# A change to a kernel

A Trainium2 kernel in Tile for eight cores. Each change is traced through the code before it is run; then its result is given, and at the end why.

## The inputs

From the reference program:

~~~python
kernel_name = 'mk_seq_postln_d1_jaxref_r8_0f6d5a'
~~~

The reference program's inputs, by name, type and shape, before any split over the cores:

~~~text
L0_attn_x: bfloat16 [2, 1024, 512]
L0_attn_Wq: bfloat16 [512, 512]
L0_attn_Wk: bfloat16 [512, 128]
L0_attn_Wv: bfloat16 [512, 128]
L0_attn_Wo: bfloat16 [512, 512]
L0_ffn_gate_w: bfloat16 [16, 512]
L0_ffn_w_gate_up: bfloat16 [16, 256, 512]
L0_ffn_w_down: bfloat16 [16, 512, 128]
L0_ffn_shared_w_gate_up: bfloat16 [1024, 512]
L0_ffn_shared_w_down: bfloat16 [512, 512]
~~~

## The kernel

This version passes the check below.

~~~python
import numpy as np
import ml_dtypes
from contextlib import ExitStack
import concourse.bass as bass
from concourse import mybir
BF = mybir.dt.bfloat16
F16 = mybir.dt.float16
F32 = mybir.dt.float32
E = mybir.EngineType
ACTF = mybir.ActivationFunctionType
ALU = mybir.AluOpType
PSUM = bass.MemoryType.PSUM
ALL = ("core_a", "core_b", "hbm")
GROUPS = [list(range(8))]
S = 1024
D = 512
EPS = 1e-5
def input_shard_spec():
    return {
        "L0_attn_x": ("core_a", None, None),
        "L0_ffn_w_gate_up": (ALL, None, None),
        "L0_ffn_w_down": (ALL, None, None),
        "L0_ffn_shared_w_gate_up": (ALL, None),
        "L0_ffn_shared_w_down": (ALL, None),
    }
def _tables():
    inv = 1.0 / 10000.0 ** (np.arange(0, 16, 2, dtype=np.float64) / 16)
    ang = np.arange(S, dtype=np.float64)[None, :] * inv[:, None]
    cos, sin = np.cos(ang), np.sin(ang)
    tab = np.zeros((32, S), np.float64)
    for d in range(16):
        tab[d] = cos[d // 2]
        tab[16 + d] = sin[d // 2] * (1.0 if d % 2 == 0 else -1.0)
    tab = np.tile(tab, (4, 1)).astype(np.float16)
    p = np.arange(128)[:, None]
    i = np.arange(32)[None, :]
    per = []
    for c in range(4):
        mask = (p <= 4 * i + c).astype(ml_dtypes.bfloat16).view(np.float16)
        per.append(np.concatenate([tab[:, 256 * c : 256 * c + 256], tab[:, c::4], mask], 1))
    ident = np.eye(128)
    perm = np.zeros((128, 128))
    for j in range(4):
        for d in range(16):
            perm[32 * j + d, 32 * j + d] = 1
            perm[32 * j + 16 + (d ^ 1), 32 * j + d] = 1
            perm[32 * j + (d ^ 1), 32 * j + 16 + d] = 1
            perm[32 * j + 16 + d, 32 * j + 16 + d] = 1
    cst = np.concatenate([ident, perm], 1).astype(ml_dtypes.bfloat16)
    return np.ascontiguousarray(np.stack(per)), cst
def kernel(tc, ins, outs):
    nc = tc.nc
    x, Wq, Wk, Wv, Wo = (ins["L0_attn_" + n] for n in ("x", "Wq", "Wk", "Wv", "Wo"))
    gate_w, wgu, wd, sgu, sd = (
        ins["L0_ffn_" + n] for n in ("gate_w", "w_gate_up", "w_down", "shared_w_gate_up", "shared_w_down")
    )
    out = outs[0]
    per, cst = _tables()
    per_d = nc.inline_tensor(per, name="per_c")
    cst_d = nc.inline_tensor(cst, name="cst_c")
    pid = nc.partition_id()
    c = pid % 4
    ab = pid // 4
    with ExitStack() as st:
        const = st.enter_context(tc.tile_pool(name="const", bufs=1))
        att = st.enter_context(tc.tile_pool(name="att", bufs=1))
        early = st.enter_context(tc.tile_pool(name="early", bufs=1))
        first_cm = tc.tile_pool(name="first", bufs=1, reuse_waits="tile")
        first = first_cm.__enter__()
        misc = st.enter_context(tc.tile_pool(name="misc", bufs=2, space=PSUM))
        ybank = st.enter_context(tc.tile_pool(name="ybank", bufs=1, space=PSUM))
        start_cm = tc.tile_pool(name="start", bufs=5, space=PSUM, reuse_waits="tile")
        startp = start_cm.__enter__()
        st.enter_context(tc.manual_schedule(engines={E.PE, E.Pool, E.DVE, E.Activation}))
        def mt(shape, dt=F32):
            return misc.tile(shape, dt, tag="m", name="m")
        def ps_tile(shape, dt=F32):
            return startp.tile(shape, dt, tag="p", name="p")
        kg = [const.tile([128, 8, 256], F16, name=f"kg{G}") for G in range(2)]
        vg = const.tile([128, 8, 256], F16, name="vg")
        gs = const.tile([128, 8, 768], BF, name="gs")
        ge = [const.tile([128, 8, 1536], BF, name=f"ge{e}") for e in range(2)]
        every = [const.tile([128, 8, D], BF, name="ev0")] + [
            const.tile([128, 8, D // 2], BF, name=f"ev{h}") for h in (1, 2)
        ]
        shared = [kg[0], vg, kg[1], gs, *ge, *every]
        cc = st.enter_context(
            tc.collective(replica_groups=GROUPS, shared_outs=[t[:] for t in shared], sems=9)
        )
        def allgather(n, src):
            dst = shared[n]
            inc = cc.remote_dma_broadcast_einops(
                dst[:], src, remote_sem=cc.sems[n], repeat="R p f -> S p R f"
            )
            cc.wait_inc(cc.sems[n], inc, acquire=[dst[:]])
        cs = const.tile([128, 256], BF, name="cs")
        nc.scalar.dma_start(out=cs[:], in_=cst_d[:, :])
        ident, perm = cs[:, 0:128], cs[:, 128:256]
        wk = first.tile([128, 4, 128], BF, name="wk")
        nc.scalar.dma_start(out=wk[:], in_=Wk[:, :].rearrange("(k p) n -> p k n", p=128))
        xk = first.tile([128, 2, D], BF, name="xk")
        nc.sync.dma_start(
            out=xk[:], in_=x[0, :, :].rearrange("(c b p) h -> c p b h", c=4, p=128)[bass.ds(c, 1)].squeeze(0)
        )
        wv = first.tile([128, 4, 128], BF, name="wv")
        nc.sync.dma_start(out=wv[:], in_=Wv[:, :].rearrange("(k p) n -> p k n", p=128))
        pc = const.tile([128, 544], F16, name="pc")
        nc.sync.dma_start(out=pc[:], in_=per_d[:, :, :][bass.ds(c, 1)].squeeze(0))
        tk, tq, mk = pc[:, 0:256], pc[:, 256:512], pc[:, 512:544].bitcast(BF)
        wq = first.tile([128, 4, 512], BF, name="wq")
        nc.sync.dma_start(out=wq[:], in_=Wq[:, :].rearrange("(k p) n -> p k n", p=128))
        xo = const.tile([128, 2, D], BF, name="xo")
        nc.sync.dma_start(
            out=xo[:], in_=x[0, :, :].rearrange("(t p c) h -> c p t h", c=4, p=128)[bass.ds(c, 1)].squeeze(0)
        )
        sgu_n = early.tile([128, D], BF, name="sgu_n")
        nc.sync.dma_start(out=sgu_n[:], in_=sgu[:, :])
        sd_n = early.tile([64, D], BF, name="sd_n")
        nc.sync.dma_start(out=sd_n[:], in_=sd[:, :])
        zz = const.tile([128, 512], BF, name="zz")
        nc.vector.memset(zz[:], 0.0)
        pw = const.tile([128, 1], F32, name="pw")
        nc.gpsimd.memset(pw[:], -0.5)
        vaug = const.tile([128, 8, 8, 32], F16, name="vaug")
        nc.gpsimd.memset(vaug[:], 1.0)
        KT = [att.tile([128, 4, S], F16, name=f"KT{G}") for G in range(2)]
        QT = [att.tile([128, 4, 256], F16, name=f"QT{G}") for G in range(2)]
        ptz = {off: att.tile([128, 16, 128], BF, name=f"ptz{off}") for off in (32, 64, 96)}
        for G in range(2):
            nc.vector.memset(KT[G][:].rearrange("p j k -> p (j k)").bitcast(F32), 0.0)
        for off in ptz:
            nc.gpsimd.memset(ptz[off][:, :, 0:off], 0.0)
        def spin(n, alloc=ps_tile, w=256):
            ps = alloc([128, 512])
            for _ in range(n):
                nc.tensor.matmul(ps[:, 0:w], zz[:, 0:128], zz[:, 0:w], start=True, stop=True)
        spin(9, w=512)
        wkd = first.tile([128, 32, 2, 16], BF, name="wkd")
        wqd = first.tile([128, 32, 2, 16, 4], BF, name="wqd")
        wkd_v = wkd[:].rearrange("p (k G j) s d -> p k G (j s d)", k=4, G=2)
        wqd_v = wqd[:].rearrange("p (k G j) s d e -> p k G e (j s d)", k=4, G=2)
        for s_, eng in ((0, nc.vector.tensor_copy), (1, nc.scalar.copy)):
            eng(wkd[:, :, s_, :], wk[:].rearrange("p k (g d) -> p (k g) d", d=16))
        wqd_g = wqd[:].rearrange("p (k G j) s d e -> p G s k j d e", k=4, G=2)
        wq_g = wq[:].rearrange("p k (G j e d) -> p G k j d e", G=2, j=4, e=4)
        def dup_q(eng, G, s_):
            for k in range(4):
                eng(wqd_g[:, G, s_, k], wq_g[:, G, k])
        def xposes(dst, src):
            for b, eng in ((0, nc.vector.tensor_copy), (1, nc.scalar.copy)):
                ps = ps_tile([128, 4, 128], BF)
                for k in range(4):
                    nc.tensor.transpose(ps[:, k, :], src[:, b, 128 * k : 128 * k + 128], ident)
                eng(dst[:, :, 128 * b : 128 * b + 128], ps[:])
        xkT = first.tile([128, 4, 256], BF, name="xkT")
        xposes(xkT, xk)
        spin(4)
        kab = first.tile([128, 2, 256], F16, name="kab")
        for G in range(2):
            ps = ps_tile([128, 256])
            for k in range(4):
                nc.tensor.matmul(ps[:], wkd_v[:, k, G], xkT[:, k, :], start=k == 0, stop=k == 3)
            nc.vector.tensor_mul(kab[:, G], ps[:], tk)
        psv = ps_tile([128, 2, 128])
        for b in range(2):
            for k in range(4):
                nc.tensor.matmul(
                    psv[:, b, :], xkT[:, k, 128 * b : 128 * b + 128], wv[:, k, :], start=k == 0, stop=k == 3
                )
        km = [first.tile([128, 256], F16, name=f"km{G}") for G in range(2)]
        vm = first.tile([128, 256], F16, name="vm")
        for G, eng in ((0, nc.vector.tensor_copy), (1, nc.scalar.copy)):
            ps = ps_tile([128, 256])
            nc.tensor.matmul(ps[:], perm, kab[:, G], start=True, stop=True)
            if G == 1:
                nc.scalar.copy(vm[:], psv[:].rearrange("p b n -> p (b n)"))
            eng(km[G][:], ps[:])
        allgather(0, km[0][:])
        allgather(1, vm[:])
        allgather(2, km[1][:])
        dup_q(nc.vector.tensor_copy, 0, 0)
        dup_q(nc.scalar.copy, 0, 1)
        xoT = first.tile([128, 4, 256], BF, name="xoT")
        spin(8)
        xposes(xoT, xo)
        dup_q(nc.vector.tensor_copy, 1, 0)
        dup_q(nc.scalar.copy, 1, 1)
        gu_n = early.tile([128, 4, D], BF, name="gu_n")
        nc.scalar.dma_start(out=gu_n[:], in_=wgu[:, :, :].rearrange("e (b p) h -> p (e b) h", p=128))
        wd_n = early.tile([128, 8, 128], BF, name="wd_n")
        nc.scalar.dma_start(out=wd_n[:], in_=wd[:, :, :].rearrange("e (b p) i -> p (e b) i", p=128))
        gw_n = early.tile([16, D], BF, name="gw_n")
        nc.scalar.dma_start(out=gw_n[:], in_=gate_w[:, :])
        wo = const.tile([128, 4, D], BF, name="wo")
        nc.scalar.dma_start(out=wo[:], in_=Wo[:, :].rearrange("(k p) n -> p k n", p=128))
        def keys(G, eng, js):
            src = kg[G][:].rearrange("p (a r) f -> p a r f", a=2)
            for j in js:
                rows = slice(32 * j, 32 * j + 32)
                eng(
                    KT[G][rows, j, :].rearrange("p (r t) -> p r t", r=4),
                    src[rows, bass.ds(ab, 1)].squeeze(1),
                )
        def queries(G, alloc):
            for e2 in range(2):
                ps = alloc([128, 2, 256])
                for e in range(2):
                    for k in range(4):
                        nc.tensor.matmul(
                            ps[:, e, :], wqd_v[:, k, G, 2 * e2 + e], xoT[:, k, :], start=k == 0, stop=k == 3
                        )
                    if e == 0:
                        yield
                nc.vector.tensor_mul(
                    QT[G][:, 2 * e2 : 2 * e2 + 2, :], ps[:], tq.unsqueeze(1).to_broadcast([128, 2, 256])
                )
                yield
        keys(0, nc.vector.tensor_copy, (0, 1))
        keys(0, nc.gpsimd.tensor_copy, (2,))
        keys(0, nc.scalar.copy, (3,))
        for _ in queries(0, ps_tile):
            pass
        vgb = vg[:].rearrange("p (a r) f -> p a r f", a=2)[:, bass.ds(ab, 1)].squeeze(1)
        vgb = vgb.rearrange("p r (b g d) -> p (r b) g d", b=2, g=8)
        nc.vector.tensor_copy(vaug[:, :, :, 0:16], vgb)
        idf = const.tile([128, 128], F32, name="idf")
        ident16 = const.tile([128, 128], F16, name="ident16")
        me = [early.tile([128, 1536], BF, name=f"me{e}") for e in range(2)]
        gT = const.tile([128, 4, 16], F32, name="gT")
        def expert_chunks():
            ms = early.tile([128, 768], BF, name="ms")
            ps = mt([128, 768], BF)
            for k in range(4):
                nc.tensor.transpose(ps[:, 128 * k : 128 * k + 128], sgu_n[:, 128 * k : 128 * k + 128], ident)
            for s in range(4):
                nc.tensor.transpose(
                    ps[:, 512 + 64 * s : 576 + 64 * s], sd_n[:, 128 * s : 128 * s + 128], ident[0:64, 0:64]
                )
            nc.vector.tensor_copy(ms[:], ps[:])
            allgather(3, ms[:])
            yield
            for e in range(2):
                ps = mt([128, 4, 2, 128], BF)
                for k in range(4):
                    for b in range(2):
                        nc.tensor.transpose(ps[:, k, b, :], gu_n[:, 2 * e + b, 128 * k : 128 * k + 128], ident)
                    if k == 1:
                        yield
                nc.vector.tensor_copy(me[e][:, 0:1024], ps[:].rearrange("p k b i -> p (k b i)"))
                yield
                ps = mt([128, 512], BF)
                for b in range(4):
                    nc.tensor.transpose(ps[:, 128 * b : 128 * b + 128], wd_n[:, 4 * e + b, :], ident)
                nc.vector.tensor_copy(me[e][:, 1024:1536], ps[:])
                allgather(4 + e, me[e][:])
                yield
            ps = mt([128, 4, 16], BF)
            for k in range(4):
                nc.tensor.transpose(ps[:, k, :], gw_n[:, 128 * k : 128 * k + 128], ident[0:16, 0:16])
            nc.vector.tensor_copy(gT[:], ps[:])
            nc.vector.tensor_copy(idf[:], ident)
            nc.vector.tensor_copy(ident16[:], ident)
            yield
        sgu_g = gs[:, :, 0:512].rearrange("p r (k i) -> p r k i", k=4)
        sd_g = gs[:, :, 512:768].rearrange("p r (s h) -> p s r h", s=4)
        gu_g = [g[:, :, 0:1024].rearrange("p r (k i) -> p r k i", k=4) for g in ge]
        wd_g = [g[:, :, 1024:1536] for g in ge]
        start_cm.__exit__(None, None, None)
        def units(half):
            if half == 0:
                return [(half, G, kbs) for G in range(2) for kbs in ((0,), (1,), (2, 3))]
            return [(half, G, kbs) for G in range(2) for kbs in ((0,), (1,), (2,), (3,), (4,), (5,), (6, 7))]
        on = [att.tile([128, 2, 16, 16], F16, name=f"on{h}") for h in range(2)]
        class Attn:
            def __init__(self, spool, pvpool):
                self.spool, self.pvpool, self.rowtile = spool, pvpool, False
                self.pts = {}
            @staticmethod
            def geom(u):
                half, G, kbs = u
                pos = 0
                for kb in kbs:
                    off = max(0, 32 * kb - 128 * half)
                    yield kb, off, 128 - off, 32 * kb >= 128 * half, pos
                    pos += 4 * (128 - off)
            def scores(self, u, jp):
                half, G, kbs = u
                sp = self.spool.tile([128, 2, 512], F32, name="sp")
                w = 0
                for kb, off, n, diag, pos in self.geom(u):
                    w = pos + 4 * n
                    for a in range(2):
                        j = 2 * jp + a
                        rows = slice(32 * j, 32 * j + 32) if self.rowtile else slice(0, 128)
                        nc.tensor.matmul(
                            sp[:, a, pos:w].rearrange("p (e n) -> p e n", e=4),
                            KT[G][rows, j, 128 * kb : 128 * kb + 128],
                            QT[G][rows, :, 128 * half + off : 128 * half + 128],
                            start=True,
                            stop=True,
                        )
                for kb, off, n, diag, pos in self.geom(u):
                    w = pos + 4 * n
                    if jp == 0:
                        self.pts[u, kb] = ptz[off] if off else att.tile([128, 16, 128], BF, name="pt", tag="pt", bufs=3)
                    nc.scalar.activation(
                        self.pts[u, kb][:, 8 * jp : 8 * jp + 8, off:128].rearrange("p (a e) n -> p a e n", a=2),
                        sp[:, :, pos:w].rearrange("p a (e n) -> p a e n", e=4),
                        ACTF.Exp,
                        scale=0.25,
                    )
            def values(self, u):
                half, G, kbs = u
                if kbs[0] == 0:
                    self.pv = self.pvpool.tile([128, 16, 32], F32, name="pv")
                last = kbs[-1] == (3 if half == 0 else 7)
                for kb, off, n, diag, pos in self.geom(u):
                    pt = self.pts[u, kb]
                    if diag:
                        d = pt[:, :, off : off + 32]
                        nc.vector.tensor_mul(d, d, mk.unsqueeze(1).to_broadcast([128, 16, 32]))
                    for j in range(4):
                        for e in range(4):
                            nc.tensor.matmul(
                                self.pv[:, 4 * j + e, 0:17],
                                pt[:, 4 * j + e, :],
                                vaug[:, kb, 4 * G + j, 0:17],
                                start=kb == 0 and j == 0 and e == 0,
                                stop=last and kb == kbs[-1] and j == 3 and e == 3,
                            )
                if last:
                    rs = att.tile([128, 16], F32, name="rs", bufs=2)
                    nc.vector.reciprocal(rs[:], self.pv[:, :, 16])
                    nc.vector.tensor_mul(
                        on[half][:, G], self.pv[:, :, 0:16], rs[:].unsqueeze(2).to_broadcast([128, 16, 16])
                    )
        def layernorm(dst, src, lo=0, hi=None):
            stt = work.tile([128, 6], F32, name="stt")
            nc.vector.bn_stats(stt[:], src)
            mv = work.tile([128, 2], F32, name="mv")
            nc.vector.bn_aggr(mv[:], stt[:])
            rstd = work.tile([128, 1], F32, name="rstd")
            nc.gpsimd.tensor_scalar_add(rstd[:], mv[:, 1:2], EPS)
            nc.gpsimd.tensor_tensor(rstd[:], rstd[:], pw[:], ALU.pow)
            def apply():
                for d, s in zip(dst, [src] if len(dst) == 1 else [src[:, 0:256], src[:, 256:512]]):
                    nc.vector.tensor_scalar(d, s, mv[:, 0:1], rstd[:], ALU.subtract, ALU.mult)
            return apply
        class Post:
            def __init__(self, half, alloc):
                self.half, self.alloc = half, alloc
            def flip(self):
                of = on[self.half][:].rearrange("p G h d -> p (G h d)")
                ps = self.alloc([128, 4, 128], F16)
                idh = ident16[:]
                for k in range(4):
                    nc.tensor.transpose(ps[:, k, :], of[:, 128 * k : 128 * k + 128], idh)
                oT = work.tile([128, 4, 128], F16, name="oT")
                nc.vector.tensor_copy(oT[:], ps[:])
                self.oT = oT
            def proj(self):
                ps = self.alloc([128, 512], F32)
                for k in range(4):
                    nc.tensor.matmul(ps[:], self.oT[:, k, :], wo[:, k, :], start=k == 0, stop=k == 3)
                r = work.tile([128, 512], F32, name="r", tag="r")
                nc.vector.tensor_add(r[:], ps[:], xo[:, self.half, :])
                self.x1 = work.tile([128, 512], F32, name="x1")
                self.ln = layernorm([self.x1[:]], r[:])
            def xT(self):
                self.ln()
                ps = self.alloc([128, 4, 128], F32)
                for k in range(4):
                    nc.tensor.transpose(ps[:, k, :], self.x1[:, 128 * k : 128 * k + 128], idf[:])
                self.x1T = work.tile([128, 4, 128], F16, name="x1T")
                x1Tf = self.x1Tf = work.tile([128, 4, 128], F32, name="x1Tf", bufs=1)
                nc.vector.tensor_copy(x1Tf[:], ps[:])
                nc.vector.tensor_copy(self.x1T[:], x1Tf[:])
            def route(self):
                lg = self.alloc([128, 16], F32)
                for k in range(4):
                    nc.tensor.matmul(lg[:], self.x1Tf[:, k, :], gT[:, k, :], start=k == 0, stop=k == 3)
                l = work.tile([128, 16], F32, name="l")
                nc.vector.tensor_copy(l[:], lg[:])
                m8 = work.tile([128, 8], F32, name="m8")
                nc.vector.max(m8[:], l[:])
                nm = work.tile([128, 1], F32, name="nm")
                nc.vector.tensor_scalar_mul(nm[:], m8[:, 0:1], -1.0)
                p = work.tile([128, 16], F32, name="p")
                nc.scalar.activation(p[:], l[:], ACTF.Exp, bias=nm[:])
                self.rt = l, m8, p
            def route2(self):
                l, m8, p = self.rt
                pm = work.tile([128, 16], F32, name="pm")
                den = work.tile([128, 1], F32, name="den")
                nc.vector.scalar_tensor_tensor(
                    pm[:], l[:], m8[:, 1:2], p[:], ALU.is_ge, ALU.mult, accum_out=den[:]
                )
                rd = work.tile([128, 1], F32, name="rd")
                nc.vector.reciprocal(rd[:], den[:])
                self.cb = work.tile([128, 16], BF, name="cb")
                nc.vector.tensor_scalar(self.cb[:], pm[:], rd[:], 0.5, ALU.mult, ALU.mult)
            def cT(self):
                ps = self.alloc([16, 128], BF)
                nc.tensor.transpose(ps[:], self.cb[:], ident)
                self.cbT = work.tile([16, 128], BF, name="cbT")
                nc.vector.tensor_copy(self.cbT[:], ps[:])
                self.cw = work.tile([128, 2, 8, 128], BF, name="cw")
            def cwb(self, q):
                ps = self.alloc([128, 4, 128], F32)
                for i in range(4):
                    e = 2 * (4 * (q % 2) + i) + q // 2
                    nc.tensor.matmul(ps[:, i, :], ident[0:16, e : e + 1].to_broadcast([16, 128]), self.cbT[:], start=True, stop=True)
                nc.vector.tensor_copy(self.cw[:, q // 2, 4 * (q % 2) : 4 * (q % 2) + 4, :], ps[:])
        class Ffn:
            def __init__(self, post, gpool, ypool):
                self.post, self.gpool, self.ypool = post, gpool, ypool
                self.gu = []
                self.deep = False
            def gate_up(self, batch, which, q):
                if q == 0:
                    self.gu = self.gu[:which] + [self.gpool()]
                dst = self.gu[which]
                for k in range(4):
                    if batch == 0:
                        lw = sgu_g[:, 4 * which + q, k, :]
                    else:
                        lw = gu_g[(batch - 1) // 2][:, 4 * ((batch - 1) % 2) + q, k, 128 * which : 128 * which + 128]
                    nc.tensor.matmul(
                        dst[:, 128 * q : 128 * q + 128], lw, self.post.x1T[:, k, :], start=k == 0, stop=k == 3
                    )
                if which == 1 and q == 1:
                    self.s2 = work.tile([128, 512], BF, name="s2")
                    nc.vector.scalar_tensor_tensor(self.s2[:], self.th[:], 1.0, self.gu[0], ALU.add, ALU.mult)
                if q < 3:
                    return
                if which == 0:
                    th = work.tile([128, 512], BF, name="th")
                    nc.scalar.activation(th[:], dst, ACTF.Tanh, scale=0.5)
                    self.th = th
                    return
                a = work.tile([128, 4, 128], BF, name="a")
                af = a[:].rearrange("p e t -> p (e t)")
                if batch == 0:
                    nc.vector.scalar_tensor_tensor(af, self.s2[:], 0.5, dst, ALU.mult, ALU.mult)
                else:
                    s3 = work.tile([128, 512], BF, name="s3")
                    nc.vector.tensor_mul(s3[:], self.s2[:], dst)
                    b = batch - 1
                    cwv = self.post.cw[:, b // 2, 4 * (b % 2) : 4 * (b % 2) + 4, :]
                    nc.vector.tensor_mul(af, s3[:], cwv.rearrange("p e t -> p (e t)"))
                self.a = a
            def down(self, batch, q, a):
                if batch == 0:
                    if q == 0:
                        self.y = self.ypool()
                    rhs = sd_g[:, q]
                else:
                    b = batch - 1
                    rhs = wd_g[b // 2][:, 4 * (b % 2) + q, :]
                nc.tensor.matmul(
                    self.y, a[:, q, :], rhs, start=batch == 0 and q == 0, stop=batch == 4 and q == 3
                )
            def chunks(self, p, router=True):
                side = [p.route, None, p.route2, p.cT, None] + [lambda q=q: p.cwb(q) for q in range(4)]
                if not router:
                    side = []
                prev = None
                for batch in range(6):
                    g = [("g", batch, 0, q) for q in range(4)] if batch < 5 else []
                    u = [("g", batch, 1, q) for q in range(4)] if batch < 5 else []
                    pa = prev
                    dn = [("d", batch - 1, q, pa) for q in range(4)] if pa is not None else []
                    ch = g + u + dn if self.deep else g + dn + u
                    for i, t in enumerate(ch):
                        if t[0] == "g":
                            self.gate_up(*t[1:])
                        else:
                            self.down(*t[1:])
                        if side and (batch, i) > (0, 0) and i < (8, 4, 0)[min(batch, 2)]:
                            f = side.pop(0)
                            if f:
                                f()
                        yield
                    prev = self.a
            def finish(self, pieces):
                r2 = work.tile([128, 512], F32, name="r2", tag="r")
                nc.vector.tensor_add(r2[:], self.y, self.post.x1[:])
                fin = work.tile([128, 512], BF, name="fin")
                w = 512 // len(pieces)
                parts = [fin[:, w * i : w * i + w] for i in range(len(pieces))]
                layernorm(parts, r2[:])()
                half = self.post.half
                for i, (n, part) in enumerate(zip(pieces, parts)):
                    allgather(n, part)
                for i, n in enumerate(pieces):
                    for b in range(2):
                        nc.sync.dma_start(
                            out=out[b, 512 * half : 512 * half + 512, w * i : w * i + w].rearrange(
                                "(p c) h -> p c h", c=4
                            ),
                            in_=shared[n][:, 4 * b : 4 * b + 4, :],
                        )
        def take(gen, n):
            for _ in range(n):
                if next(gen, "end") == "end":
                    return False
            return True
        def yalloc(shape, dt=F32):
            return ybank.tile(shape, dt, tag="y", name="y")
        post = [Post(0, mt), Post(1, None)]
        def ytile():
            return ybank.tile([128, 512], F32, tag="y", name="y")[:]
        fA = Ffn(post[0], lambda: mt([128, 512])[:], ytile)
        def filler_a():
            p = post[0]
            for st_ in (p.flip, p.proj, None, None, None, p.xT):
                if st_:
                    st_()
                else:
                    spin(3, mt)
                yield
            p.alloc = yalloc
            yield from fA.chunks(p)
        seq = units(0) + units(1)
        n_a = len(units(0))
        ex = expert_chunks()
        fill = filler_a()
        with tc.tile_pool(name="spool", bufs=2, space=PSUM, reuse_waits="tile") as spool, tc.tile_pool(
            name="pvpool", bufs=1, space=PSUM, reuse_waits="tile"
        ) as pvpool:
            at = Attn(spool, pvpool)
            at.scores(seq[0], 0)
            at.scores(seq[0], 1)
            q1 = queries(1, mt)
            take(q1, 2)
            at.scores(seq[1], 0)
            take(q1, 3)
            keys(1, nc.vector.tensor_copy, (0, 1))
            keys(1, nc.gpsimd.tensor_copy, (2, 3))
            first_cm.__exit__(None, None, None)
            work = st.enter_context(tc.tile_pool(name="work", bufs=2, reuse_waits="tile"))
            for i, u in enumerate(seq):
                if i + 1 < len(seq):
                    at.scores(seq[i + 1], 1)
                at.values(u)
                if i + 2 < len(seq):
                    at.scores(seq[i + 2], 0)
                if i < n_a - 1:
                    take(ex, 2)
                else:
                    take(fill, 2)
        with tc.tile_pool(name="xpool", bufs=5, space=PSUM, reuse_waits="tile") as xpool:
            def xt(shape, dt=F32):
                return xpool.tile(shape, dt, tag="x", name="x")
            p = post[1]
            p.alloc = xt
            fA.gpool, fA.deep = (lambda: xt([128, 512])[:]), True
            fB = Ffn(p, fA.gpool, ytile)
            fB.deep = True
            for f, n in (
                (p.flip, 2),
                (p.proj, 11),
                (p.xT, 4),
                (p.route, 5),
                (p.route2, 3),
                (p.cT, 2),
                (lambda: p.cwb(0), 2),
                (lambda: p.cwb(1), 2),
                (lambda: p.cwb(2), 2),
                (lambda: p.cwb(3), 0),
            ):
                f()
                take(fill, n)
            while take(fill, 1):
                pass
            gB = fB.chunks(p, router=False)
            take(gB, 8)
            fA.finish([6])
            for _ in gB:
                pass
            fB.finish([7, 8])
~~~

## The check

Each version is built for the chip and then run in the instruction-level simulator with its race detector on. The run must end, and the outputs must be finite and agree with the reference within bounds. A version can fail by a data race, a semaphore race, a deadlock, NaN or inf, wrong values, a read of memory that it has not written, or a refusal by the build. The simulator fills memory that was never written with NaN and refuses most reads of bytes that still belong to an earlier tile. Tile gives a tile its slot at its first write; tiles of one tag take their slots in the order in which the code first writes them, while other ready work may be reordered; a deadlock over slots is found when the kernel is built.

## Change 1, to the kernel above

~~~diff
--- before.py
+++ after.py
@@ -36,7 +36,7 @@
     i = np.arange(32)[None, :]
     per = []
     for c in range(4):
-        mask = (p <= 4 * i + c).astype(ml_dtypes.bfloat16).view(np.float16)
+        mask = np.where(p <= 4 * i + c, 0.0, -1e30).astype(ml_dtypes.bfloat16).view(np.float16)
         per.append(np.concatenate([tab[:, 256 * c : 256 * c + 256], tab[:, c::4], mask], 1))
     ident = np.eye(128)
     perm = np.zeros((128, 128))
@@ -273,7 +273,7 @@
         on = [att.tile([128, 2, 16, 16], F16, name=f"on{h}") for h in range(2)]
         class Attn:
             def __init__(self, spool, pvpool):
-                self.spool, self.pvpool, self.rowtile = spool, pvpool, False
+                self.spool, self.pvpool = spool, pvpool
                 self.pts = {}
             @staticmethod
             def geom(u):
@@ -286,19 +286,24 @@
             def scores(self, u, jp):
                 half, G, kbs = u
                 sp = self.spool.tile([128, 2, 512], F32, name="sp")
-                w = 0
-                for kb, off, n, diag, pos in self.geom(u):
-                    w = pos + 4 * n
-                    for a in range(2):
-                        j = 2 * jp + a
-                        rows = slice(32 * j, 32 * j + 32) if self.rowtile else slice(0, 128)
-                        nc.tensor.matmul(
-                            sp[:, a, pos:w].rearrange("p (e n) -> p e n", e=4),
-                            KT[G][rows, j, 128 * kb : 128 * kb + 128],
-                            QT[G][rows, :, 128 * half + off : 128 * half + 128],
-                            start=True,
-                            stop=True,
-                        )
+                def cols(a, pos, n):
+                    return sp[:, a, pos : pos + 4 * n].rearrange("p (e n) -> p e n", e=4)
+                blocks = list(self.geom(u))
+                for a in range(2):
+                    todo = [(kb, off, n, diag, pos, m) for m in (0, 1) for kb, off, n, diag, pos in blocks if diag or not m]
+                    for x_, (kb, off, n, diag, pos, m) in enumerate(todo):
+                        flags = dict(start=x_ == 0, stop=x_ == len(todo) - 1)
+                        if m:
+                            nc.tensor.matmul(
+                                cols(a, pos, n)[:, :, 0:32], ident, mk.unsqueeze(1).to_broadcast([128, 4, 32]), **flags
+                            )
+                        else:
+                            nc.tensor.matmul(
+                                cols(a, pos, n),
+                                KT[G][:, 2 * jp + a, 128 * kb : 128 * kb + 128],
+                                QT[G][:, :, 128 * half + off : 128 * half + 128],
+                                **flags,
+                            )
                 for kb, off, n, diag, pos in self.geom(u):
                     w = pos + 4 * n
                     if jp == 0:
@@ -316,9 +321,6 @@
                 last = kbs[-1] == (3 if half == 0 else 7)
                 for kb, off, n, diag, pos in self.geom(u):
                     pt = self.pts[u, kb]
-                    if diag:
-                        d = pt[:, :, off : off + 32]
-                        nc.vector.tensor_mul(d, d, mk.unsqueeze(1).to_broadcast([128, 16, 32]))
                     for j in range(4):
                         for e in range(4):
                             nc.tensor.matmul(
@@ -460,10 +462,7 @@
                 nc.tensor.matmul(
                     self.y, a[:, q, :], rhs, start=batch == 0 and q == 0, stop=batch == 4 and q == 3
                 )
-            def chunks(self, p, router=True):
-                side = [p.route, None, p.route2, p.cT, None] + [lambda q=q: p.cwb(q) for q in range(4)]
-                if not router:
-                    side = []
+            def chunks(self):
                 prev = None
                 for batch in range(6):
                     g = [("g", batch, 0, q) for q in range(4)] if batch < 5 else []
@@ -476,10 +475,6 @@
                             self.gate_up(*t[1:])
                         else:
                             self.down(*t[1:])
-                        if side and (batch, i) > (0, 0) and i < (8, 4, 0)[min(batch, 2)]:
-                            f = side.pop(0)
-                            if f:
-                                f()
                         yield
                     prev = self.a
             def finish(self, pieces):
@@ -511,20 +506,15 @@
         def ytile():
             return ybank.tile([128, 512], F32, tag="y", name="y")[:]
         fA = Ffn(post[0], lambda: mt([128, 512])[:], ytile)
-        def filler_a():
-            p = post[0]
-            for st_ in (p.flip, p.proj, None, None, None, p.xT):
-                if st_:
-                    st_()
-                else:
-                    spin(3, mt)
-                yield
-            p.alloc = yalloc
-            yield from fA.chunks(p)
+        pa = post[0]
+        def ffn_a():
+            pa.alloc = yalloc
+            fA.deep = True
+            yield from fA.chunks()
         seq = units(0) + units(1)
         n_a = len(units(0))
         ex = expert_chunks()
-        fill = filler_a()
+        fill = ffn_a()
         with tc.tile_pool(name="spool", bufs=2, space=PSUM, reuse_waits="tile") as spool, tc.tile_pool(
             name="pvpool", bufs=1, space=PSUM, reuse_waits="tile"
         ) as pvpool:
@@ -534,20 +524,33 @@
             q1 = queries(1, mt)
             take(q1, 2)
             at.scores(seq[1], 0)
-            take(q1, 3)
-            keys(1, nc.vector.tensor_copy, (0, 1))
-            keys(1, nc.gpsimd.tensor_copy, (2, 3))
-            first_cm.__exit__(None, None, None)
-            work = st.enter_context(tc.tile_pool(name="work", bufs=2, reuse_waits="tile"))
+            keys(1, nc.gpsimd.tensor_copy, range(4))
+            side = [pa.route, pa.route2, pa.cT] + [lambda q=q: pa.cwb(q) for q in range(4)]
             for i, u in enumerate(seq):
                 if i + 1 < len(seq):
                     at.scores(seq[i + 1], 1)
                 at.values(u)
                 if i + 2 < len(seq):
                     at.scores(seq[i + 2], 0)
-                if i < n_a - 1:
+                if i == 0:
+                    take(q1, 3)
+                    first_cm.__exit__(None, None, None)
+                    work = st.enter_context(tc.tile_pool(name="work", bufs=2, reuse_waits="tile"))
+                elif i <= 5:
+                    take(ex, (1, 2, 1, 0, 1)[i - 1])
+                elif i == 6:
+                    take(ex, 1)
+                    pa.flip()
+                elif i == 7:
+                    take(ex, 1)
+                    pa.proj()
+                elif i == 8:
                     take(ex, 2)
+                elif i == 9:
+                    pa.xT()
                 else:
+                    if i > 10 and side:
+                        side.pop(0)()
                     take(fill, 2)
         with tc.tile_pool(name="xpool", bufs=5, space=PSUM, reuse_waits="tile") as xpool:
             def xt(shape, dt=F32):
@@ -573,7 +576,7 @@
                 take(fill, n)
             while take(fill, 1):
                 pass
-            gB = fB.chunks(p, router=False)
+            gB = fB.chunks()
             take(gB, 8)
             fA.finish([6])
             for _ in gB:
~~~

### Trace

1. The diff, hunk by hunk.
 - `_tables`: mask values become 0 and -1e30, bf16 bits viewed as F16, in columns 512:544 of `pc`.
 - `Attn.__init__`: `rowtile` goes.
 - `scores`: per bank `a` of `sp` one start/stop group, with an added matmul of `ident` and `mk`.
 - `values`: the DVE mask multiply on `pt` goes.
 - `Ffn.chunks`: the `side` list goes, and the signature with it.
 - `filler_a` becomes `ffn_a`, with `fA.deep = True` at its start; flip, proj and xT leave the filler.
 - The loop over `seq`: `keys(1, ...)` all on gpsimd, `q1`, `first` exit and `work` opening move to i == 0, a new schedule for `ex`, flip, proj, xT, `side` and `fill`.
 - The tail: `gB = fB.chunks()`.

2. Mask bits. The bf16 pattern of -1e30 is 0xF14A. As F16 its exponent field is 28, neither inf nor NaN, and `np.concatenate` with F16 tables keeps the bits. `pc[:, 512:544].bitcast(BF)` gives them back. Scores become about -1e30, the activation takes 0.25 of that, and Exp gives 0. Everything stays finite.

3. Mask geometry. The matmul gives `ident.T @ mk`, thus row p, column i gets mk[p, i]; the other products are zeros. The output `cols(a, pos, n)[:, :, 0:32]` starts at query column 128*half+off, which is 32*kb on a diagonal block. The query is then 4*(32*kb+i)+c and the key 128*kb+p, so the condition p <= 4i+c is right. n is never below 32 (off at most 96). Both operands are BF in SBUF, and the moving one is 128 columns with a zero step. Values agree.

4. PSUM bits. Does one `start` per bank serve several blocks? Unit (0, G, (2, 3)): kb 2 has off 64, n 64, pos 0, columns 0:256; kb 3 has n 32, pos 256, columns 256:384. The todo order is kb2 scores (start), kb3 scores, kb2 mask, kb3 mask (stop). The Trainium skill's page on PSUM says that `first_mm` clears the bits of the whole 2 KiB bank and that a later matmul overwrites where the bit is clear and adds where it is set. So kb3 scores overwrite, and both masks add. `sp[:, a]` is 512 fp32, one bank, so a = 0 and a = 1 do not disturb each other. Unit (0, 0, (0,)): scores start, mask stop. Unit (1, 0, (2,)): off 0, diag false, one matmul with both flags. This closes.

5. Removed multiply. `values` now reads `pt` straight from the activation. The zero columns of `ptz[off]` come from the gpsimd memset, as earlier, and the masked entries are exact zeros from Exp. The `pt` tag has 3 buffers; after `values(i)` only i+1 and i+2 are live. This closes. `rowtile` was never set true, so its loss changes nothing.

6. `q1` and `first`. `queries` yields four times; `take(q1, 2)` before the loop, `take(q1, 3)` at i == 0 after `scores(seq[2], 0)`. The first G = 1 unit is seq[3], whose scores with jp 0 come at i = 1. `QT[1]` and `KT[1]` are written by then in program order. `wqd` and `xoT` are last used there, before `first_cm.__exit__`. `work` is opened at i == 0 and first used at i = 6. The `keys` copies are SBUF to SBUF, legal for gpsimd.

7. The single `ybank` slot. len(seq) is 6 + 14 = 20. `fill` gives 2 chunks per trip from i = 10, and its first `next` sets `pa.alloc = yalloc`. `side` has 7 items, popped at i = 11 to 17: route, route2, cT, cwb 0 to 3. Deep order puts batch 0 in chunks 1–8, batch 1 gate in 9–12, up in 13–16, down of batch 0 in 17–20. Does `self.y` take the slot before the last `cwb`? Chunk 17 runs at i = 18, cwb(3) at i = 17. `cw` for batch 1 is read at chunk 16 (i = 17), and cwb(0) was at i = 14. No slot cycle here.

8. Gate and up banks. `misc` has 2 slots. In batch 0, `gu[0]` and `gu[1]` take both; `gu[0]` is last read by the `s2` op at which 1, q 1, so batch 1's `gu[0]` finds it free, and `gu[1]` is read by `af` at q 3. `ex` is over before i = 10. No cycle.

9. The schedule of `ex` against its consumers. Segments of `expert_chunks`, counted by yield: 1 is `ms`; 2 is expert 0, k 0–1; 3 is expert 0, k 2–3 with its copy; 4 is `wd_n` of expert 0 and `allgather(4)`; 5, 6, 7 are the same for expert 1; 8 is `gT`, `idf` and `nc.vector.tensor_copy(ident16[:], ident)`. Takes: `(1, 2, 1, 0, 1)[i - 1]` gives totals 1, 3, 4, 4, 5 at i = 1 to 5. At i = 6 `take(ex, 1)` makes 6, then `pa.flip()` runs. At i = 7 the total is 7, then `pa.proj()`. At i = 8 `take(ex, 2)` runs segment 8 and ends the generator.

10. What does `flip` read at i = 6? `idh = ident16[:]`, then `nc.tensor.transpose(ps[:, k, :], of[...], idh)`. Is `ident16` written anywhere earlier? It is declared with `const.tile([128, 128], F16, name="ident16")`, and its only writer is the copy in segment 8. In the version before, trips 0 to 4 took two each, ten in all, so all eight segments were out before flip at i = 5. Now flip is emitted two trips before the write. Tile derives dependencies from program order, so the later copy can only be a write after this read and cannot feed it. The transposes read bytes with no writer behind them. Nothing in the diff adds another copy.

11. The other consumers of segment 8. `pa.xT()` at i = 9 reads `idf`, written at i = 8; `route` at i = 11 reads `gT`. Both are in order. `on[0]` is complete at i = 5, before flip. Only `ident16` is early.

12. The tail. `p.flip` of post[1] comes long after segment 8. `fill` resumes with `fA.gpool` switched to `xt`; `finish` and the allgathers are untouched.

13. Weighing. The mask arithmetic, PSUM groups and slots hold. The read of `ident16` at i = 6 precedes its only write in program order on every schedule. It is forecast to be met as a read of never-written memory; NaN through the transposes into `oT` would be its follow-up, and a builder complaint about a tile with no write yet is the less likely form.

Verdict before the run: it reads memory that it has not written, or goes out of bounds (chance of passing: 3 in 100).

### Result

The version read memory that it had not written, or went out of bounds.

~~~text
concourse.bass_interp.WorkerFailure: Worker process crashed during simulation: 1 (exit code 1), 2 (exit code 1), 3 (exit code 1), 4 (exit code 1), 5 (exit code 1), 6 (exit code 1), 7 (exit code 1), 8 (exit code 1)
Worker 1 raised RuntimeError: Attempt to read data for sbuf tensor ident16_314 (id: 47) accessed memory that's uninitialized
(The other workers' errors are in this exception's `raised`, and on stderr.)
~~~

## Trying a fix

Step 10 found this fault: the message's `ident16_314` is the `ident16` tile that `pa.flip()` reads at trip 6, before its only copy. A repair needs that write ahead of the read in `pa.flip()`; beside the declaration, it no longer depends on how `ex` is taken.

~~~diff
--- before.py
+++ after.py
@@ -226,4 +226,5 @@
         idf = const.tile([128, 128], F32, name="idf")
         ident16 = const.tile([128, 128], F16, name="ident16")
+        nc.vector.tensor_copy(ident16[:], ident)
         me = [early.tile([128, 1536], BF, name=f"me{e}") for e in range(2)]
         gT = const.tile([128, 4, 16], F32, name="gT")
@@ -260,5 +261,4 @@
             nc.vector.tensor_copy(gT[:], ps[:])
             nc.vector.tensor_copy(idf[:], ident)
-            nc.vector.tensor_copy(ident16[:], ident)
             yield
         sgu_g = gs[:, :, 0:512].rearrange("p r (k i) -> p r k i", k=4)
~~~

The copy now precedes both flips in program order, and its source `cs` is loaded long before. No tile, slot or semaphore count is added; `idf` and `gT` are still written at trip 8, ahead of `xT` and `route`. The remaining risk is a fault that the crash hid, in the grouped mask matmuls or in the new order of the filler; the recount of both finds none. Chance of passing: 88 in 100.

The patched version passed the check.

The run confirms that writing `ident16` beside its declaration, ahead of both flips, ends the refusal and lets the rest agree with the reference; the patched version was not run on a chip. It cures the fault: the real write now comes before its readers. All parts of the change stay. The copy into `ident16` merely leaves `expert_chunks` and takes its place earlier in the Vector engine's program order. `idf` and `gT` need no mending.

## Why change 1 failed

The deciding rule is Tile's and the check's: dependencies follow the order in which the code issues accesses, so a later copy cannot feed an earlier read, and this read of unwritten memory is refused. Before the change, the ten takes of trips 0 to 4 issued all eight segments ahead of flip at trip 5. After it, only six segments are issued when flip comes at trip 6.

On a chip the transposes would use whatever bytes lay in that SBUF, so `oT` for half 0 would be wrong: harm, likely, not run.

The trace in hindsight. The forecast was right, by the true cause. Steps 9 and 10 decided it, and their counts hold on recounting.

`idf` and `gT` are written ahead of their readers, and the patched version leaves both writes where they were. Its pass leaves no fault shown by the simulator in the mask groups or the slots; it settles nothing about the chip.

To carry over. When a change respaces a generator whose segments also write constants, or moves a reader of them, count the yields issued before each reader of those constants, not only before the generator's main results.
